# A change to a kernel

A Trainium2 kernel in Tile for eight cores. Each change is traced through the code before it is run; then its result is given, and at the end why.

## The inputs

From the reference program:

~~~python
kernel_name = 'mk_adj_ffn_d2_adj_256_c34b57'
~~~

The reference program's inputs, by name, type and shape, before any split over the cores:

~~~text
x: bfloat16 [3327, 256]
adj: bfloat16 [3327, 3327]
L0_gnn_W: bfloat16 [256, 256]
L0_ffn_Wg: bfloat16 [8, 256]
L0_ffn_bg: bfloat16 [8]
L0_ffn_W1: bfloat16 [8, 1024, 256]
L0_ffn_b1: bfloat16 [8, 1024]
L0_ffn_W2: bfloat16 [8, 256, 1024]
L0_ffn_b2: bfloat16 [8, 256]
L1_gnn_W: bfloat16 [256, 256]
L1_gnn_b: bfloat16 [256]
L1_ffn_ln_w: bfloat16 [256]
L1_ffn_ln_b: bfloat16 [256]
L1_ffn_W: bfloat16 [256, 256]
L1_ffn_b: bfloat16 [256]
~~~

## The kernel

This version passes the check below.

~~~python
import concourse.bass as bass
import concourse.tile as tile
from concourse import mybir
from concourse.masks import make_identity
ACT = mybir.ActivationFunctionType
ALU = mybir.AluOpType
AX = mybir.AxisListType
BF = mybir.dt.bfloat16
HF = mybir.dt.float16
ENG = mybir.EngineType
F32 = mybir.dt.float32
I32 = mybir.dt.int32
N = 3327
NP = 3328
CAP = 160
NS = 8 * CAP
NB = NS // 128
PAD = 3224
L = 416
T = 832
Q = 104
KT = 26
EPS = 1e-5
DSPLIT = 1664
RG = [list(range(8))]
MAGIC = 1594964096.0
K1 = -2.253598286535116
K0 = 2.2827170399537615
FFN_STEP = 3.6
FFN_GROUPS = ((0,), (1,), (2,), (3,))
FFN_ORDER = (
    (-1.171, "vT", 0), (-0.712, "tanh", 0), (-0.594, "I", 0), (0.001, "silu", 0), (0.15, "mean", 0), (0.916, "m2", 0),
    (0.998, "vT", 2), (1.125, "sq", 0), (1.131, "tanh", 2), (1.161, "u", 0), (1.198, "E2", 0), (1.393, "vT", 1),
    (1.422, "x", 0), (1.449, "ev", 0), (1.604, "seed", 0), (1.667, "z", 0), (1.691, "tanh", 1), (1.788, "I", 2),
    (1.887, "I", 1), (1.907, "silu", 2), (2.085, "dg", 0), (2.357, "mean", 2), (2.63, "silu", 1), (2.64, "m2", 2),
    (2.736, "u", 2), (2.788, "sq", 2), (2.801, "E2", 2), (2.801, "m2", 1), (2.834, "mean", 1), (2.921, "ev", 2),
    (2.976, "vT", 3), (2.982, "sq", 1), (2.984, "E2", 1), (3.042, "u", 1), (3.573, "tanh", 3), (3.601, "x", 2),
    (3.696, "I", 3), (3.739, "seed", 2), (3.756, "ev", 1), (3.785, "x", 1), (3.954, "z", 2), (4.061, "seed", 1),
    (4.235, "dg", 2), (4.28, "z", 1), (4.34, "silu", 3), (4.661, "dg", 1), (4.791, "m2", 3), (5.038, "mean", 3),
    (5.199, "sq", 3), (5.442, "E2", 3), (5.458, "u", 3), (5.548, "x", 3), (5.677, "ev", 3), (5.768, "seed", 3),
    (6.09, "z", 3), (6.274, "dg", 3),
)
def input_shard_spec():
    c = ("core_a", "core_b", "hbm")
    return {"L0_ffn_W1": (c, None, None), "L0_ffn_W2": (c, None, None)}
def kernel(tc, ins, outs):
    nc = tc.nc
    V, S_, G_, PE = nc.vector, nc.scalar, nc.gpsimd, nc.tensor
    out = outs[0]
    pid = nc.partition_id()
    off = pid * Q
    off3 = nc.s_assert_within(off + 3 * T - (pid + 1) // 8, 0, N - Q, skip_runtime_bounds_check_because="pid < 8")
    def mm(o, l, r, start, stop):
        PE.matmul(o, l, r, start=start, stop=stop, skip_group_check=True)
    def allgather(dst, src, pattern, **sizes):
        with tc.collective(replica_groups=RG, shared_outs=[dst], sems=1) as cc:
            inc = cc.remote_dma_broadcast_einops(
                dst, src, remote_sem=cc.sems[0], repeat=pattern, sizes=sizes or None)
            cc.wait_inc(cc.sems[0], inc, acquire=[dst])
    with tc.sbuf_pool(name="const", bufs=1) as C:
        S_.preload_act_table_set("silu_and_others")
        xl = C.tile([Q, 4, 256], BF, name="xl")
        x = ins["x"]
        AP_ = tc.sbuf_pool(name="apool", bufs=1)
        A_pool = AP_.__enter__()
        A = A_pool.tile([Q, 4, NP], BF, name="A")
        adj = ins["adj"]
        S_.dma_start(out=xl[:, 0:3, :], in_=x[0:3 * T, :].rearrange("(t c) d -> t c d", c=T)[:, bass.ds(off, Q), :]
                     .rearrange("t q d -> q t d"))
        S_.dma_start(out=xl[:, 3, :], in_=x[bass.ds(off3, Q), :])
        for t in range(4):
            o = off + t * T if t < 3 else off3
            nc.sync.dma_start(out=A[:, t, 0:PAD], in_=adj[bass.ds(o, Q), 0:PAD])
            nc.sync.dma_start(out=A[:, t, PAD + 1:NP], in_=adj[bass.ds(o, Q), PAD:N])
            G_.memset(A[:, t, PAD:PAD + 1], 0.0)
        WP_ = tc.sbuf_pool(name="wraw", bufs=1)
        WP = WP_.__enter__()
        ld = nc.sync.dma_start
        wsm = {}
        wsm["L0_gnn_W"] = WP.tile([128, 2, 256], BF, name="L0_gnn_Ws")
        ld(out=wsm["L0_gnn_W"][:], in_=ins["L0_gnn_W"].rearrange("(b p) d -> p b d", p=128))
        w1s = WP.tile([128, 8, 256], BF, name="w1s")
        w2s = WP.tile([128, 2, 1024], BF, name="w2s")
        ld(out=w1s[:], in_=ins["L0_ffn_W1"][0].rearrange("(b p) d -> p b d", p=128))
        ld(out=w2s[:], in_=ins["L0_ffn_W2"][0].rearrange("(b p) d -> p b d", p=128))
        wg = WP.tile([8, 256], BF, name="wg")
        ld(out=wg[:], in_=ins["L0_ffn_Wg"][:, :])
        bg = C.tile([1, 8], BF, name="bg")
        ld(out=bg[:], in_=ins["L0_ffn_bg"][None, :])
        b1s = WP.tile([64, 128], BF, name="b1s")
        ld(out=b1s[:], in_=ins["L0_ffn_b1"].rearrange("e (b p) -> (e b) p", p=128))
        b2 = C.tile([8, 256], BF, name="b2")
        ld(out=b2[:], in_=ins["L0_ffn_b2"][:, :])
        for nm in ("L1_gnn_W", "L1_ffn_W"):
            wsm[nm] = WP.tile([128, 2, 256], BF, name=nm + "s")
            ld(out=wsm[nm][:], in_=ins[nm].rearrange("(b p) d -> p b d", p=128))
        vec = WP.tile([128, 2, 2], BF, name="vec")
        ld(out=vec[:, 0, :], in_=ins["L1_gnn_b"].rearrange("(h p) -> p h", p=128))
        ld(out=vec[:, 1, :], in_=ins["L1_ffn_ln_b"].rearrange("(h p) -> p h", p=128))
        fb = C.tile([1, 256], BF, name="fb")
        ld(out=fb[:], in_=ins["L1_ffn_b"][None, :])
        lnw = WP.tile([128, 256], BF, name="lnw")
        ld(out=lnw[:], in_=ins["L1_ffn_ln_w"][None, :].broadcast_to([128, 256]))
        ib = C.tile([128, 128], BF, name="ib")
        make_identity(nc, ib[:])
        ih = C.tile([128, 128], HF, name="ih")
        V.tensor_copy(ih[:], ib[:])
        i01 = C.tile([128, 128], HF, name="i01")
        V.tensor_scalar(i01[:], ib[:], 0.01, None, ALU.mult)
        if32 = C.tile([128, 128], F32, name="if32")
        V.tensor_copy(if32[:], ib[:])
        oneb = C.tile([1, 128], BF, name="oneb")
        V.memset(oneb[:], 1.0)
        kc = C.tile([128, 2, 9], F32, name="kc")
        V.memset(kc[:], 0.0)
        V.memset(kc[:, :, 0], 1.0)
        V.memset(kc[:, :, 3], K1)
        V.memset(kc[:, :, 6], K0)
        class Rsqrt:
            def __init__(self, name, rows=Q, W=2, early=False):
                self.rows, self.W = rows, W
                self.sd = C.tile([rows, W, 9], F32, name="sd" + name)
                self.so = C.tile([rows, W, 9], F32, name="so" + name)
                (V if early else G_).memset(self.sd[:], 0.0)
                self.x = self.sd[:, :, 3:9].rearrange("q w (a b) -> q w a b", b=3)[:, :, :, 0]
                self.r = self.so[:, :, 7]
            def wide(self, ap):
                return ap[:, :, None].broadcast_to([self.rows, self.W, 2])
            def run(self):
                self.seed()
                self.scan()
            def seed(self):
                yo = self.sd[:].rearrange("q w (a b) -> q w a b", b=3)[:, :, :, 1:3]
                xi = self.sd[:, :, 3:4, None].broadcast_to([self.rows, self.W, 3, 2])
                V.tensor_scalar(yo.bitcast(I32), xi.bitcast(I32), -0.5, MAGIC, ALU.mult, ALU.add)
            def scan(self):
                f = "q w k -> q (w k)"
                V.tensor_tensor_scan(self.so[:].rearrange(f), self.sd[:].rearrange(f),
                                     kc[:self.rows, 0:self.W, :].rearrange(f), 0.0, ALU.mult, ALU.add)
            def at(self, i):
                return self.so[:, i, 7:8]
        WA = C.tile([128, 8, 4096], BF, name="WA")
        wown = C.tile([128, 4096], BF, name="wown")
        w0T = C.tile([128, 2, 256], BF, name="w0T")
        w1gT = C.tile([128, 2, 256], BF, name="w1gT")
        wfT = WP.tile([128, 2, 256], BF, name="wfT")
        wpT = C.tile([128, 2, 256], HF, name="wpT")
        wgT = C.tile([128, 2, 8], BF, name="wgT")
        b1 = C.tile([128, 64], F32, name="b1")
        cB = C.tile([128, 256], F32, name="cB")
        bcol = C.tile([128, 2], F32, name="bcol")
        AT = C.tile([128, KT, L], BF, name="AT")
        G = [C.tile([128, 13, 258], HF, name=f"G{H}") for H in range(2)]
        Sl = C.tile([Q, 4, 258], HF, name="Sl")
        mv = C.tile([Q, 4, 2], F32, name="mv")
        st = C.tile([Q, 4, 6], F32, name="st")
        dA = C.tile([Q, 4], F32, name="dA")
        dB = C.tile([Q, 4], F32, name="dB")
        dinv = C.tile([Q, 4], F32, name="dinv")
        rd = C.tile([Q, 4], F32, name="rd")
        x1 = C.tile([Q, 4, 256], F32, name="x1")
        rl = C.tile([Q, 4, 256], F32, name="rl")
        yt = C.tile([128, 2, 440], HF, name="yt")
        G_.memset(yt[:, :, 416:440], 0.0)
        srow = C.tile([1, 440], HF, name="srow")
        G_.memset(srow[:], 0.0)
        lT = C.tile([128, 2, 440], HF, name="lT")
        G_.memset(lT[:, :, 416:440], 0.0)
        comb = C.tile([Q, 4, 8], F32, name="comb")
        lh = C.tile([Q, 4, 256], HF, name="lh")
        rln = [Rsqrt(f"ln{H}", early=True) for H in range(2)]
        rdg = [Rsqrt(f"dg{H}", early=True) for H in range(2)]
        def ln_pair(src, H):
            for t in (2 * H, 2 * H + 1):
                V.bn_stats(st[:, t, :], src[:, t, :])
                V.bn_aggr(mv[:, t, :], st[:, t, :])
            V.tensor_scalar(rln[H].x, rln[H].wide(mv[:, 2 * H:2 * H + 2, 1]), EPS, None, ALU.add)
            rln[H].run()
        def share(H, width):
            with tc.collective(replica_groups=RG, shared_outs=[G[H][:]], sems=1) as cc:
                inc = 0
                for i in range(2):
                    inc += cc.remote_dma_broadcast_einops(
                        G[H][64 * i:64 * i + 64, :, 0:width], Sl[:, 2 * H + i, 0:width], remote_sem=cc.sems[0],
                        repeat="R (a b) f -> S (R a) b f", sizes=dict(a=8))
                cc.wait_inc(cc.sems[0], inc, acquire=[G[H][:]])
        PT_ = tc.psum_pool(name="psT", bufs=4)
        PT = PT_.__enter__()
        PS_ = tc.psum_pool(name="psA", bufs=1)
        PS = PS_.__enter__()
        for H in range(2):
            ln_pair(xl, H)
        junk = WP.tile([Q, DSPLIT], BF, name="junk")
        junkP = WP.tile([Q, NP - DSPLIT], BF, name="junkP")
        GRP = ((0, 9), (9, 18), (18, 26))
        hold = {}
        M_ = tc.manual_schedule(engines={ENG.PE, ENG.DVE})
        M_.__enter__()
        def row_sums(t):
            S_.activation(junk[:], A[:, t, 0:DSPLIT], ACT.Copy, accum_out=dA[:, t:t + 1])
            V.tensor_scalar(junkP[:], A[:, t, DSPLIT:NP], 1.0, 0.0, ALU.mult, ALU.add, accum_out=dB[:, t:t + 1])
        def at_transpose(t):
            for g, (k0, k1) in enumerate(GRP):
                pt = PT.tile([128, 9, Q], BF, name="pa", tag="pt")
                for k in range(k0, k1):
                    av = A[:, t, 1664 * (k // 13):1664 * (k // 13) + 1664].rearrange("q (p b) -> q b p", b=13)
                    PE.transpose(pt[:, k - k0, :], av[:, k % 13], ib[:Q, :Q])
                (S_.copy if g == 1 else V.tensor_copy)(AT[:, k0:k1, t * Q:(t + 1) * Q], pt[:, :k1 - k0, :])
        def scaled_rows(H):
            ts = slice(2 * H, 2 * H + 2)
            V.scalar_tensor_tensor(rdg[H].x, rdg[H].wide(dA[:, ts]), 1.0, rdg[H].wide(dB[:, ts]), ALU.add, ALU.add)
            rdg[H].run()
            V.tensor_tensor(rd[:, ts], rln[H].r, rdg[H].r, ALU.mult)
            for u in (2 * H, 2 * H + 1):
                V.tensor_scalar(Sl[:, u, 0:256], xl[:, u, :], mv[:, u, 0:1], rd[:, u:u + 1], ALU.subtract, ALU.mult)
            G_.tensor_copy(Sl[:, ts, 256:258], rdg[H].wide(rdg[H].r))
            G_.tensor_copy(dinv[:, ts], rdg[H].r)
            share(H, 258)
        row_sums(0)
        at_transpose(0)
        row_sums(1)
        scaled_rows(0)
        at_transpose(1)
        row_sums(2)
        at_transpose(2)
        row_sums(3)
        scaled_rows(1)
        at_transpose(3)
        itmp = C.tile([128, 160], I32, name="itmp")
        G_.iota(itmp[:, 0:CAP], [[1, CAP]], base=-2048, channel_multiplier=0)
        iotaS = C.tile([Q, CAP], HF, name="iotaS")
        G_.tensor_copy(iotaS[:], itmp[:Q, 0:CAP])
        itmp2 = C.tile([128, 128], I32, name="itmp2")
        G_.iota(itmp2[:], [[1, 128]], base=0, channel_multiplier=-1)
        U = C.tile([Q, Q], HF, name="U")
        G_.tensor_scalar(U[:], itmp2[:Q, :Q], 0.0, None, ALU.is_gt)
        ones = C.tile([Q, Q], HF, name="ones")
        G_.memset(ones[:], 1.0)
        itmp3 = C.tile([128, NB, 8], I32, name="itmp3")
        G_.iota(itmp3[:], [[128, NB], [-CAP, 8]], base=0, channel_multiplier=1)
        em = C.tile([128, NB, 8], F32, name="em")
        em2 = C.tile([128, NB, 8], F32, name="em2")
        G_.tensor_scalar(em[:], itmp3[:], 0.0, None, ALU.is_ge)
        G_.tensor_scalar(em2[:], itmp3[:], float(CAP), None, ALU.is_lt)
        G_.tensor_tensor(em[:], em[:], em2[:], ALU.mult)
        for i in range(4):
            pt = PT.tile([128, 8, 128], BF, name="pt", tag="pt")
            for j in range(8):
                b = (i % 2) * 8 + j
                if i < 2:
                    PE.transpose(pt[:, j, :], w1s[:, j, i * 128:(i + 1) * 128], ib[:])
                else:
                    PE.transpose(pt[:, j, :], w2s[:, b % 2, (b // 2) * 128:(b // 2 + 1) * 128], ib[:])
            (V.tensor_copy if i % 2 else S_.copy)(
                wown[:, i * 1024:(i + 1) * 1024], pt[:].rearrange("p a b -> p (a b)"))
        allgather(WA[:], wown[:], "R p f -> S p R f")
        mpos = WP.tile([Q, NP // Q], I32, name="mpos")
        G_.iota(mpos[:], [[1, NP // Q]], base=0, channel_multiplier=NP // Q)
        mrow = WP.tile([Q, NP // Q], F32, name="mrow")
        G_.tensor_scalar(mrow[:], mpos[:], float(PAD), None, ALU.is_equal)
        G_.tensor_scalar(mrow[:], mrow[:], -1.0, 1.0, ALU.mult, ALU.add)
        mdram = nc.dram_tensor("mask_dram", [NP], F32)
        G_.dma_start(out=mdram[:].rearrange("(p f) -> p f", p=Q), in_=mrow[:])
        mask = C.tile([Q, 4], F32, name="mask")
        G_.dma_start(out=mask[:], in_=mdram[:].rearrange("(t c) -> t c", t=4)[:, bass.ds(off, Q)].rearrange("t q -> q t"))
        ys = [PS.tile([128, L], F32, name=f"y{h}", tag=f"y{h}") for h in range(2)]
        hsl = (slice(0, 128), slice(128, 256))
        def agg_part(o, H, hs):
            for b in range(13):
                mm(o, G[H][:, b, hs], AT[:, 13 * H + b, :], H == 0 and b == 0, H == 1 and b == 12)
            if H == 0:
                for t in range(4):
                    mm(o[:, t * Q:(t + 1) * Q], Sl[:, t, hs], ih[:Q, :Q], False, False)
        def tr4(dst, src, idt, dt):
            pt = PT.tile([128, 2, 2, 128], dt, name="pw", tag="pt")
            for kh in range(2):
                for ob in range(2):
                    PE.transpose(pt[:, kh, ob, :], src[:, ob, kh * 128:(kh + 1) * 128], idt)
            V.tensor_copy(dst, pt[:].rearrange("p a b c -> p a (b c)"))
        tr4(w0T[:], wsm["L0_gnn_W"], ib[:], BF)
        pt = PT.tile([128, 2, 32], BF, name="pg", tag="pt")
        for kh in range(2):
            PE.transpose(pt[:, kh, 0:8], wg[:, kh * 128:(kh + 1) * 128], ib[:8, :8])
        V.tensor_copy(wgT[:], pt[:, :, 0:8])
        pt = PT.tile([128, 64], BF, name="pb", tag="pt")
        PE.transpose(pt[:], b1s[:], ib[:64, :64])
        V.tensor_copy(b1[:], pt[:])
        wps = WP.tile([128, 2, 256], F32, name="wps")
        wph = WP.tile([128, 2, 256], HF, name="wph")
        rm = WP.tile([128, 2], F32, name="rm")
        V.tensor_copy(bcol[:], vec[:, 0, :])
        for h in range(2):
            V.tensor_tensor(wps[:, h, :], wsm["L1_ffn_W"][:, h, :], lnw[:], ALU.mult)
        V.tensor_reduce(rm[:], wps[:], AX.X, ALU.add)
        V.tensor_scalar(rm[:], rm[:], 1.0 / 256, None, ALU.mult)
        for h in range(2):
            V.tensor_scalar(wph[:, h, :], wps[:, h, :], rm[:, h:h + 1], None, ALU.subtract)
        agg_part(ys[0][:], 0, hsl[0])
        tr4(w1gT[:], wsm["L1_gnn_W"], ib[:], BF)
        tr4(wfT[:], wsm["L1_ffn_W"], ib[:], BF)
        agg_part(ys[1][:], 0, hsl[1])
        tr4(wpT[:], wph, ih[:], HF)
        pc = PT.tile([128, 256], F32, name="pc", tag="pt")
        for kh in range(2):
            mm(pc[:], vec[:, 1, kh:kh + 1].broadcast_to([128, 128]), wfT[:, kh, :], kh == 0, False)
        mm(pc[:], oneb[:, :], fb[:, :], False, True)
        V.tensor_copy(cB[:], pc[:])
        agg_part(ys[0][:], 1, hsl[0])
        V.tensor_copy(yt[:, 0, 0:L], ys[0][:])
        agg_part(ys[1][:], 1, hsl[1])
        V.tensor_copy(yt[:, 1, 0:208], ys[1][:, 0:208])
        S_.copy(yt[:, 1, 208:L], ys[1][:, 208:L])
        M_.__exit__(None, None, None)
        md = C.tile([Q, 4], F32, name="md")
        for H in range(2):
            V.tensor_scalar(md[:, 2 * H:2 * H + 2], rdg[H].sd[:, :, 3], 0.0, None, ALU.is_gt)
        dinv2 = C.tile([Q, 4], F32, name="dinv2")
        V.tensor_tensor(dinv2[:], md[:], dinv[:], ALU.mult)
        V.tensor_tensor(md[:], dinv2[:], mask[:], ALU.mult)
        WP_.__exit__(None, None, None)
        AP_.__exit__(None, None, None)
        MP_ = tc.sbuf_pool(name="moe", bufs=1)
        MP = MP_.__enter__()
        def transpose_rows(src, dst, pool, tag):
            for t in src[1]:
                pt = pool.tile([128, 2, Q], HF, name="ptr", tag=tag)
                for kh in range(2):
                    PE.transpose(pt[:, kh, :], src[0][:, t, kh * 128:(kh + 1) * 128], ih[:Q, :Q])
                S_.copy(dst[:, :, t * Q:(t + 1) * Q], pt[:])
        if True:
            ps_p = []
            for t in range(4):
                p = PT.tile([128, 256], F32, name="p", tag="pt")
                for kh in range(2):
                    mm(p[:], yt[:, kh, t * Q:t * Q + 128], w0T[:, kh, :], kh == 0, kh == 1)
                ps_p.append(p)
            for H in range(2):
                for t in (2 * H, 2 * H + 1):
                    S_.activation(rl[:, t, :], ps_p[t][:Q, :], ACT.Relu, scale=dinv[:, t:t + 1])
                    V.tensor_tensor(x1[:, t, :], rl[:, t, :], xl[:, t, :], ALU.add)
                ln_pair(x1, H)
                for t in (2 * H, 2 * H + 1):
                    V.tensor_scalar(lh[:, t, :], x1[:, t, :], mv[:, t, 0:1], rln[H].at(t % 2), ALU.subtract, ALU.mult)
            for H in range(2):
                transpose_rows((lh, (2 * H, 2 * H + 1)), lT, PT, "pt")
            ps = PS.tile([1, L], F32, name="ps", tag="y0")
            for k in range(KT):
                mm(ps[:], G[k // 13][:, k % 13, 256:257], AT[:, k, :], k == 0, False)
            for t in range(4):
                mm(ps[:, t * Q:(t + 1) * Q], Sl[:, t, 256:257], ih[:Q, :Q], False, t == 3)
            V.tensor_copy(srow[:, 0:L], ps[:])
        PS_.__exit__(None, None, None)
        PT_.__exit__(None, None, None)
        PG_ = tc.psum_pool(name="psG", bufs=2)
        PG = PG_.__enter__()
        PO_ = tc.psum_pool(name="psO", bufs=1)
        PO = PO_.__enter__()
        gs = C.tile([Q, 4, 8], F32, name="gs")
        m8 = C.tile([Q, 4, 8], F32, name="m8")
        p = PG.tile([128, 4, 8], F32, name="pg2", tag="p")
        for t in range(4):
            for kh in range(2):
                mm(p[:, t, :], lT[:, kh, t * Q:t * Q + 128], wgT[:, kh, :], t == 0 and kh == 0, False)
            mm(p[:, t, :], oneb[:, :], bg[:, :], False, True)
        V.tensor_copy(gs[:], p[:Q])
        for t in range(4):
            V.max(m8[:, t, :], gs[:, t, :])
        sel = C.tile([Q, 4, 8], HF, name="sel")
        V.tensor_tensor(sel[:], gs[:], m8[:, :, 1:2].broadcast_to([Q, 4, 8]), ALU.is_ge)
        pr = PG.tile([Q, 40], F32, name="pr", tag="p")
        mm(pr[:, 0:32], U[:], sel[:].rearrange("q t e -> q (t e)"), True, False)
        for t in range(4):
            mm(pr[:, 8 * t + 8:40], ones[:], sel[:, t:t + 1, :].broadcast_to([Q, 4 - t, 8]), False, t == 3)
        slot = C.tile([Q, 4, 8], F32, name="slot")
        V.scalar_tensor_tensor(slot[:].rearrange("q t e -> q (t e)"), sel[:].rearrange("q t e -> q (t e)"), -2048.0,
                               pr[:, 0:32], ALU.mult, ALU.add)
        P = MP.tile([Q, 4, NS], HF, name="P")
        PTs = MP.tile([128, NB, 440], HF, name="PTs")
        G_.memset(PTs[:, :, 416:440], 0.0)
        xg = MP.tile([128, 2, NS], HF, name="xg")
        yT = MP.tile([128, 2, NS], HF, name="yT")
        yS = MP.tile([128, NB, 256], HF, name="yS")
        wsl = MP.tile([128, NB], F32, name="wsl")
        hT = [MP.tile([128, 8, CAP], HF, name=f"hT{i}") for i in range(2)]
        df = MP.tile([Q, 4], F32, name="df")
        th = MP.tile([Q, 4], F32, name="th")
        g12 = MP.tile([Q, 2, 4], F32, name="g12")
        c2 = MP.tile([Q, 4, 8], F32, name="c2")
        lt1 = MP.tile([Q, 4, 8], F32, name="lt1")
        ch = MP.tile([Q, 4, 8], HF, name="ch")
        cov = MP.tile([Q, 4, 8], F32, name="cov")
        chT = MP.tile([8, 440], HF, name="chT")
        G_.memset(chT[:], 0.0)
        cmax = C.tile([1, 1], F32, name="cmax")
        cint = C.tile([1, 1], I32, name="cint")
        def build(e):
            for t in range(4):
                eng = G_ if e > 1 and t == 3 else V
                eng.tensor_scalar(P[:, t, e * CAP:(e + 1) * CAP], iotaS[:], slot[:, t, e:e + 1], None, ALU.is_equal)
        def gather(c0, c1, early=False):
            for kh in range(2):
                pt = PG.tile([128, 512], F32, name="pgx", tag="p")
                for t in range(4):
                    mm(pt[:, 0:c1 - c0], lh[:, t, kh * 128:(kh + 1) * 128], P[:, t, c0:c1], t == 0, t == 3)
                (V.tensor_copy if kh and not early else S_.copy)(xg[:, kh, c0:c1], pt[:, 0:c1 - c0])
        def combine():
            V.tensor_tensor(df[:], m8[:, :, 1], m8[:, :, 0], ALU.subtract)
            S_.activation(th[:], df[:], ACT.Tanh, scale=0.5)
            V.tensor_scalar(g12[:, 0, :], th[:], -0.5, 0.5, ALU.mult, ALU.add)
            V.tensor_scalar(g12[:, 1, :], th[:], 0.5, 0.5, ALU.mult, ALU.add)
            b8 = lambda ap: ap.broadcast_to([Q, 4, 8])
            V.tensor_tensor(lt1[:], gs[:], b8(m8[:, :, 0:1]), ALU.is_lt)
            V.tensor_tensor(c2[:], lt1[:], sel[:], ALU.mult)
            V.tensor_tensor(c2[:], c2[:], b8(g12[:, 1, :, None]), ALU.mult)
            V.tensor_tensor(comb[:], gs[:], b8(m8[:, :, 0:1]), ALU.is_equal)
            V.tensor_tensor(comb[:], comb[:], b8(g12[:, 0, :, None]), ALU.mult)
            V.tensor_tensor(comb[:], comb[:], c2[:], ALU.add)
            V.tensor_copy(ch[:], comb[:])
            V.tensor_reduce(cmax[:], pr[0:1, 32:40], AX.X, ALU.max)
            V.tensor_copy(cint[:], cmax[:])
            V.scalar_tensor_tensor(cov[:], slot[:], float(CAP - 2048), comb[:], ALU.is_ge, ALU.mult)
        def combine_T():
            pt = PG.tile([128, 4, Q], HF, name="pct", tag="p")
            for t in range(4):
                PE.transpose(pt[:8, t, :], ch[:, t, :], ih[:Q, :Q])
            V.tensor_copy(chT[:, 0:L], pt[:8].rearrange("p t q -> p (t q)"))
        acc = [PO.tile([128, 2, 256], F32, name=f"acc{i}") for i in range(2)]
        def b2_term():
            for t in range(4):
                mm(acc[t // 2][:, t % 2, :], chT[:, t * Q:t * Q + 128], b2[:, :], t % 2 == 0, False)
        def slot_rows(b):
            bs = slice(b * 128, b * 128 + 128)
            pt = PG.tile([128, 4, Q], HF, name="ppt", tag="p")
            for t in range(4):
                PE.transpose(pt[:, t, :], P[:, t, bs], ih[:Q, :Q])
            (V.tensor_copy if b % 2 else S_.copy)(PTs[:, b, 0:L], pt[:].rearrange("p t q -> p (t q)"))
            pw = PG.tile([128, 8], F32, name="pwt", tag="p")
            for t in range(4):
                mm(pw[:], P[:, t, bs], ch[:, t, :], t == 0, t == 3)
            wj = MP.tile([128, 8], F32, name=f"wj{b}")
            V.tensor_tensor_reduce(wj[:], pw[:], em[:, b, :], 1.0, 0.0, ALU.mult, ALU.add, wsl[:, b:b + 1])
        with tc.psum_pool(name="psH", bufs=3) as PH, tc.psum_pool(name="psY", bufs=1) as PY:
            def hidden(e):
                h = hT[e % 2]
                for g0, g1 in ((0, 3), (3, 6), (6, 8)):
                    ph = PH.tile([128, 3, CAP], F32, name="ph", tag="ph")
                    for hb in range(g0, g1):
                        for kh in range(2):
                            c0 = kh * 1024 + hb * 128
                            mm(ph[:, hb - g0, :], WA[:, e, c0:c0 + 128], xg[:, kh, e * CAP:(e + 1) * CAP],
                               hb == g0 and kh == 0, kh == 1)
                    for hb in range(g0, g1):
                        bc = b1[:, e * 8 + hb:e * 8 + hb + 1]
                        if hb % 2 and e:
                            V.tensor_scalar(h[:, hb, :], ph[:, hb - g0, :], bc, 0.0, ALU.add, ALU.max)
                        else:
                            S_.activation(h[:, hb, :], ph[:, hb - g0, :], ACT.Relu, bias=bc)
            def out_T(e):
                h = hT[e % 2]
                py = PY.tile([128, 2, CAP], F32, name="py", tag="py")
                for dh in range(2):
                    for hb in range(8):
                        c0 = 2048 + hb * 256 + dh * 128
                        mm(py[:, dh, :], WA[:, e, c0:c0 + 128], h[:, hb, :], dh == 0 and hb == 0, hb == 7)
                S_.copy(yT[:, :, e * CAP:(e + 1) * CAP], py[:])
            def out_rows(b):
                pt = PG.tile([128, 2, 128], HF, name="pyt", tag="p")
                for dh in range(2):
                    PE.transpose(pt[:, dh, :], yT[:, dh, b * 128:(b + 1) * 128], ih[:])
                V.tensor_scalar(yS[:, b, :], pt[:].rearrange("p a c -> p (a c)"), wsl[:, b:b + 1], None, ALU.mult)
            def scatter(b):
                for t in range(4):
                    mm(acc[t // 2][:, t % 2, :], PTs[:, b, t * Q:t * Q + 128], yS[:, b, :], False, b == NB - 1)
            done = lambda e: (e + 1) * CAP // 128
            M_ = tc.manual_schedule(engines={ENG.PE, ENG.DVE})
            M_.__enter__()
            for e in range(8):
                build(e)
            combine()
            gather(0, 3 * CAP, True)
            rows_done = t_done = s_done = 0
            for i in range(11):
                if i < 8:
                    hidden(i)
                if i == 0:
                    gather(3 * CAP, 6 * CAP)
                if i == 1:
                    gather(6 * CAP, NS)
                    combine_T()
                    b2_term()
                if 0 <= i - 1 < 8:
                    out_T(i - 1)
                if 0 <= i - 1:
                    lim = done(min(i - 1, 7))
                    while rows_done < lim:
                        slot_rows(rows_done)
                        rows_done += 1
                if i >= 3:
                    while s_done < t_done:
                        scatter(s_done)
                        s_done += 1
                if i >= 2:
                    lim = done(min(i - 2, 7))
                    while t_done < lim:
                        out_rows(t_done)
                        t_done += 1
            M_.__exit__(None, None, None)
            assert s_done == NB
            for H in range(2):
                V.tensor_tensor(x1[:, 2 * H:2 * H + 2, :], acc[H][:Q], x1[:, 2 * H:2 * H + 2, :], ALU.add)
        PO_.__exit__(None, None, None)
        PG_.__exit__(None, None, None)
        cval = nc.values_load(cint[0:1, 0:1], min_val=0, max_val=L)
        with tc.If(cval > CAP):
            hbuf = [MP.tile([128, 440], HF, name=f"hb{i}") for i in range(2)]
            for hbt in hbuf:
                G_.memset(hbt[:, 416:440], 0.0)
            with tc.psum_pool(name="psH2", bufs=2) as PH, tc.psum_pool(name="psY2", bufs=2) as PY:
                for e in range(8):
                    y = [PY.tile([128, 2, 256], F32, name=f"ye{i}", tag=f"ye{i}") for i in range(2)]
                    for hb in range(8):
                        ph = PH.tile([128, L], F32, name="phd", tag="ph")
                        for kh in range(2):
                            c0 = kh * 1024 + hb * 128
                            mm(ph[:], WA[:, e, c0:c0 + 128], lT[:, kh, 0:L], kh == 0, kh == 1)
                        hcur = hbuf[hb % 2]
                        bc = b1[:, e * 8 + hb:e * 8 + hb + 1]
                        S_.activation(hcur[:, 0:L], ph[:], ACT.Relu, bias=bc)
                        w2 = WA[:, e, 2048 + hb * 256:2048 + (hb + 1) * 256]
                        for t in range(4):
                            mm(y[t // 2][:, t % 2, :], hcur[:, t * Q:t * Q + 128], w2,
                               hb == 0 and t % 2 == 0, hb == 7)
                    for t in range(4):
                        V.scalar_tensor_tensor(x1[:, t, :], y[t // 2][:Q, t % 2, :], cov[:, t, e:e + 1],
                                               x1[:, t, :], ALU.mult, ALU.add)
        MP_.__exit__(None, None, None)
        FP_ = tc.sbuf_pool(name="ffn", bufs=1)
        FP = FP_.__enter__()
        us = [FP.tile([128, 256], HF, name=f"us{c}") for c in range(4)]
        v0 = [FP.tile([Q, 256], HF, name=f"v0{c}") for c in range(4)]
        dg = [FP.tile([128, Q], HF, name=f"dg{c}") for c in range(4)]
        tt = [FP.tile([128, 2, Q], HF, name=f"t{c}") for c in range(4)]
        mt = [FP.tile([128, 2, 128], HF, name=f"m{c}") for c in range(4)]
        ms = [FP.tile([128, 2, 128], HF, name=f"ms{c}") for c in range(4)]
        xc = FP.tile([Q, 4, 256], F32, name="xc")
        ob = FP.tile([Q, 4, 256], BF, name="ob")
        og = [FP.tile([Q, 8, 256], BF, name=f"og{c}") for c in range(4)]
        mone = FP.tile([128, 1], HF, name="mone")
        G_.memset(mone[:], 1.0 / 256)
        sq = [FP.tile([Q, 2], F32, name=f"sq{g}") for g in range(4)]
        rv = [Rsqrt(f"v{g}", W=1) for g in range(4)]
        for c in range(4):
            G_.memset(mt[c][:], 0.0)
            G_.memset(ms[c][:], 0.0)
            G_.memset(dg[c][96:128, :], 1.0)
            G_.tensor_copy(us[c][96:128, :], cB[96:128, :])
        qrow = C.tile([1, 256], HF, name="qrow")
        wS = C.tile([128, 2, 256], HF, name="wS")
        rsm = C.tile([Q, 4], F32, name="rsm")
        PS_ = tc.psum_pool(name="psA2", bufs=1)
        PS = PS_.__enter__()
        PB_ = tc.psum_pool(name="psB2", bufs=4)
        PB = PB_.__enter__()
        ys = [PS.tile([128, L], F32, name=f"z{h}", tag=f"y{h}") for h in range(2)]
        for H in range(2):
            ts = slice(2 * H, 2 * H + 2)
            ln_pair(x1, H)
            V.tensor_tensor(rd[:, ts], rln[H].r, md[:, ts], ALU.mult)
            for t in (2 * H, 2 * H + 1):
                V.tensor_scalar(Sl[:, t, 0:256], x1[:, t, :], mv[:, t, 0:1], rd[:, t:t + 1], ALU.subtract, ALU.mult)
            share(H, 256)
        for H in range(2):
            ts = slice(2 * H, 2 * H + 2)
            V.tensor_tensor(rsm[:, ts], rln[H].r, mask[:, ts], ALU.mult)
            for t in (2 * H, 2 * H + 1):
                V.tensor_scalar(lh[:, t, :], x1[:, t, :], mv[:, t, 0:1], rsm[:, t:t + 1], ALU.subtract, ALU.mult)
            transpose_rows((lh, (2 * H, 2 * H + 1)), lT, PB, "p")
        M_ = tc.manual_schedule(engines={ENG.PE, ENG.DVE, ENG.Activation})
        M_.__enter__()
        zst = C.tile([128, 2, 6], F32, name="zst")
        zmv = C.tile([128, 2, 2], F32, name="zmv")
        for h in range(2):
            zt = PB.tile([128, L], F32, name=f"zt{h}", tag="p")
            for kh in range(2):
                mm(zt[:], w1gT[:, kh, h * 128:(h + 1) * 128], lT[:, kh, 0:L], kh == 0, kh == 1)
            V.bn_stats(zst[:, h, :], zt[:])
            V.bn_aggr(zmv[:, h, :], zst[:, h, :])
        zall = C.tile([128, 8, 4], F32, name="zall")
        allgather(zall[:], zmv[:].rearrange("p a b -> p (a b)"), "R p f -> S p R f")
        agg_part(ys[0][:], 0, hsl[0])
        agg_part(ys[1][:], 0, hsl[1])
        agg_part(ys[0][:], 1, hsl[0])
        zv = zall[:].rearrange("p r (h s) -> p h s r", s=2)
        e2 = C.tile([128, 2, 8], F32, name="e2")
        sm = C.tile([128, 2], F32, name="sm")
        sqz = C.tile([128, 2], F32, name="sqz")
        vr = C.tile([128, 2], F32, name="vr")
        rz = Rsqrt("z", rows=128)
        V.tensor_tensor(e2[:], zv[:, :, 0, :], zv[:, :, 0, :], ALU.mult)
        V.tensor_tensor(e2[:], e2[:], zv[:, :, 1, :], ALU.add)
        V.tensor_reduce(sm[:], zv[:, :, 0, :], AX.X, ALU.add)
        V.tensor_reduce(sqz[:], e2[:], AX.X, ALU.add)
        V.tensor_scalar(sm[:], sm[:], float(L) / N, None, ALU.mult)
        V.tensor_tensor(vr[:], sm[:], sm[:], ALU.mult)
        V.tensor_scalar(vr[:], vr[:], -float(N) / (N - 1), None, ALU.mult)
        V.scalar_tensor_tensor(vr[:], sqz[:], float(L) / (N - 1), vr[:], ALU.mult, ALU.add)
        V.tensor_scalar(rz.x, rz.wide(vr[:]), 0.0, None, ALU.max)
        rz.run()
        istd = C.tile([128, 2], F32, name="istd")
        V.tensor_tensor(istd[:], rz.r, rz.sd[:, :, 3], ALU.mult)
        V.tensor_scalar(istd[:], istd[:], 1e-6, None, ALU.add)
        V.reciprocal(istd[:], istd[:])
        V.tensor_tensor(sm[:], sm[:], bcol[:], ALU.add)
        V.tensor_tensor(sm[:], bcol[:], sm[:], ALU.subtract)
        V.tensor_tensor(sm[:], sm[:], istd[:], ALU.mult)
        pi = PS.tile([128, 256], F32, name="pi")
        pq = PS.tile([128, 256], F32, name="pq")
        for h in range(2):
            mm(pi[:, h * 128:(h + 1) * 128], istd[:, h:h + 1].broadcast_to([128, 128]), if32[:], h == 0, True)
            mm(pq[:, h * 128:(h + 1) * 128], sm[:, h:h + 1].broadcast_to([128, 128]), if32[:], h == 0, True)
        for kh in range(2):
            V.tensor_tensor(wS[:, kh, :], pi[:], w1gT[:, kh, :], ALU.mult)
        S_.copy(qrow[:], pq[0:1, :])
        S_.copy(yt[:, 0, 0:L], ys[0][:])
        agg_part(ys[1][:], 1, hsl[1])
        V.tensor_copy(yt[:, 1, 0:208], ys[1][:, 0:208])
        S_.copy(yt[:, 1, 208:L], ys[1][:, 208:L])
        pp = [PB.tile([128, 256], F32, name=f"p3{t}", tag="p") for t in range(4)]
        for t in range(4):
            mm(pp[t][:], srow[:, t * Q:t * Q + 128], qrow[:], True, False)
            mm(pp[t][:], yt[:, 0, t * Q:t * Q + 128], wS[:, 0, :], False, False)
        for t in range(4):
            mm(pp[t][:], yt[:, 1, t * Q:t * Q + 128], wS[:, 1, :], False, True)
        seq = []
        for t in range(4):
            seq += [(2.4 * t, lambda t=t: V.scalar_tensor_tensor(
                        x1[:, t, :], pp[t][:Q, :], dinv2[:, t:t + 1], x1[:, t, :], ALU.mult, ALU.add)),
                    (2.4 * t + 1, lambda t=t: V.bn_stats(st[:, t, :], x1[:, t, :])),
                    (2.4 * t + 2, lambda t=t: V.bn_aggr(mv[:, t, :], st[:, t, :])),
                    (2.4 * t + 2.7, lambda t=t: V.tensor_scalar(
                        rv[t].x, rv[t].wide(mv[:, t:t + 1, 1]), EPS, None, ALU.add)),
                    (2.4 * t + 3.3, lambda t=t: rv[t].seed()),
                    (2.4 * t + 3.9, lambda t=t: rv[t].scan()),
                    (2.4 * t + 4.5, lambda t=t: V.tensor_scalar(
                        v0[t][:], x1[:, t, :], mv[:, t, 0:1], rv[t].at(0), ALU.subtract, ALU.mult))]
        for _, f in sorted(seq, key=lambda a: a[0]):
            f()
        M_.__exit__(None, None, None)
        PB_.__exit__(None, None, None)
        PS_.__exit__(None, None, None)
        for c in range(4):
            G_.tensor_tensor(xc[:, c, :], x1[:, c, :], cB[:Q, :], ALU.add)
        with tc.psum_pool(name="psF", bufs=1) as PF:
            vk = [PF.tile([128, 512], F32, name=f"vk{c}") for c in range(4)]
            ukt = [PF.tile([128, 512], F32, name=f"uk{c}") for c in range(2)]
            uk = [ukt[c % 2][:, 256 * (c // 2):256 * (c // 2) + 256] for c in range(4)]
            mk = [PF.tile([128, 512], F32, name=f"mk{c}") for c in range(2)]
            def f_vT(it, c):
                for h in range(2):
                    hs = slice(h * 128, h * 128 + 128)
                    o = vk[c][:, h * Q:(h + 1) * Q]
                    if it == 0:
                        mm(o, v0[c][:, hs], ih[:Q, :Q], h == 0, False)
                    else:
                        mm(o, us[c][0:105, hs], dg[c][0:105, :], h == 0, False)
            def f_tanh(it, c):
                S_.activation(tt[c][:].rearrange("p h q -> p (h q)"), vk[c][:, 0:2 * Q], ACT.Tanh)
            def f_I(it, c):
                mm(vk[c][:, 0:2 * Q], i01[:], tt[c][:].rearrange("p h q -> p (h q)"), False, True)
            def f_silu(it, c):
                S_.activation(mt[c][:, :, 0:Q], vk[c][:, 0:2 * Q].rearrange("p (h q) -> p h q", h=2), ACT.Silu)
            def f_m2(it, c):
                V.tensor_tensor(ms[c][:, :, 0:Q], mt[c][:, :, 0:Q], mt[c][:, :, 0:Q], ALU.mult)
            def f_mean(it, c):
                for h in range(2):
                    mm(mk[c % 2][:, c // 2:c // 2 + 1], mt[c][:, h, :], mone[:], h == 0, h == 1)
            def f_E2(it, c):
                for h in range(2):
                    mm(vk[c][:, 208:209], ms[c][:, h, :], mone[:], False, h == 1)
            def f_u(it, c):
                for h in range(2):
                    mm(uk[c], mt[c][:, h, :], wpT[:, h, :], h == 0, h == 1)
            def f_ev(it, c):
                if it == 29:
                    return
                if 'AAAA'[c] == "A":
                    S_.copy(us[c][0:Q, :], uk[c][0:Q, :])
                else:
                    V.tensor_copy(us[c][0:Q, :], uk[c][0:Q, :])
            def f_sq(it, g):
                S_.square(sq[g][:, 0:1], mk[g % 2][:Q, g // 2:g // 2 + 1])
            def f_x(it, g):
                V.scalar_tensor_tensor(rv[g].x, vk[g][:Q, 208:209, None].broadcast_to([Q, 1, 2]), EPS,
                                       sq[g][:, 0:1, None].broadcast_to([Q, 1, 2]), ALU.add, ALU.subtract)
            def f_seed(it, g):
                rv[g].seed()
            def f_z(it, g):
                rv[g].scan()
            def f_dg(it, c):
                r = rv[c].at(0)
                if it < 29:
                    V.tensor_scalar(dg[c][0:Q, :], ih[:Q, :Q], r, None, ALU.mult)
                else:
                    V.scalar_tensor_tensor(ob[:, c, :], uk[c][0:Q, :], r, xc[:, c, :], ALU.mult, ALU.add)
            steps = dict(vT=f_vT, tanh=f_tanh, I=f_I, silu=f_silu, m2=f_m2, mean=f_mean, E2=f_E2, u=f_u,
                         ev=f_ev, sq=f_sq, x=f_x, seed=f_seed, z=f_z, dg=f_dg)
            with tc.manual_schedule():
                for _, it, kind, j in sorted((it * FFN_STEP + t, it, k, j) for it in range(30) for t, k, j in FFN_ORDER):
                    steps[kind](it, j)
            last = [j for _, k, j in sorted(FFN_ORDER) if k == "dg"]
            with tc.collective(replica_groups=RG, shared_outs=[og[c][:] for c in range(4)], sems=4) as cc:
                incs = [cc.remote_dma_broadcast_einops(og[c][:], ob[:, c, :], remote_sem=cc.sems[i],
                                                       repeat="R q f -> S q R f") for i, c in enumerate(last)]
                for i, c in enumerate(last):
                    cc.wait_inc(cc.sems[i], incs[i], acquire=[og[c][:]])
            for i, c in enumerate(last):
                dma = (nc.sync if i % 2 == 0 else S_).dma_start
                if c < 3:
                    dma(out=out[c * T:(c + 1) * T, :].rearrange("(R q) d -> q R d", q=Q), in_=og[c][:])
                else:
                    dma(out=out[c * T:PAD, :].rearrange("(R q) d -> q R d", q=Q), in_=og[c][:, 0:7, :])
                    dma(out=out[PAD:N, :], in_=og[c][1:Q, 7, :])
        FP_.__exit__(None, None, None)
~~~

## The check

Each version is built for the chip and then run in the instruction-level simulator with its race detector on. The run must end, and the outputs must be finite and agree with the reference within bounds. A version can fail by a data race, a semaphore race, a deadlock, NaN or inf, wrong values, a read of memory that it has not written, or a refusal by the build. The simulator fills memory that was never written with NaN and refuses most reads of bytes that still belong to an earlier tile. Tile gives a tile its slot at its first write; tiles of one tag take their slots in the order in which the code first writes them, while other ready work may be reordered; a deadlock over slots is found when the kernel is built.

## Change 1, to the kernel above

~~~diff
--- before.py
+++ after.py
@@ -101,6 +101,15 @@
         ld(out=fb[:], in_=ins["L1_ffn_b"][None, :])
         lnw = WP.tile([128, 256], BF, name="lnw")
         ld(out=lnw[:], in_=ins["L1_ffn_ln_w"][None, :].broadcast_to([128, 256]))
+        mpos = WP.tile([Q, NP // Q], I32, name="mpos")
+        G_.iota(mpos[:], [[1, NP // Q]], base=0, channel_multiplier=NP // Q)
+        mrow = WP.tile([Q, NP // Q], F32, name="mrow")
+        G_.tensor_scalar(mrow[:], mpos[:], float(PAD), None, ALU.is_equal)
+        G_.tensor_scalar(mrow[:], mrow[:], -1.0, 1.0, ALU.mult, ALU.add)
+        mdram = nc.dram_tensor("mask_dram", [NP], F32)
+        ld(out=mdram[:].rearrange("(p f) -> p f", p=Q), in_=mrow[:])
+        mask = C.tile([Q, 4], F32, name="mask")
+        ld(out=mask[:], in_=mdram[:].rearrange("(t c) -> t c", t=4)[:, bass.ds(off, Q)].rearrange("t q -> q t"))
         ib = C.tile([128, 128], BF, name="ib")
         make_identity(nc, ib[:])
         ih = C.tile([128, 128], HF, name="ih")
@@ -184,6 +193,8 @@
                         G[H][64 * i:64 * i + 64, :, 0:width], Sl[:, 2 * H + i, 0:width], remote_sem=cc.sems[0],
                         repeat="R (a b) f -> S (R a) b f", sizes=dict(a=8))
                 cc.wait_inc(cc.sems[0], inc, acquire=[G[H][:]])
+        PG_ = tc.psum_pool(name="psG", bufs=2)
+        PG = PG_.__enter__()
         PT_ = tc.psum_pool(name="psT", bufs=4)
         PT = PT_.__enter__()
         PS_ = tc.psum_pool(name="psA", bufs=1)
@@ -254,15 +265,6 @@
             (V.tensor_copy if i % 2 else S_.copy)(
                 wown[:, i * 1024:(i + 1) * 1024], pt[:].rearrange("p a b -> p (a b)"))
         allgather(WA[:], wown[:], "R p f -> S p R f")
-        mpos = WP.tile([Q, NP // Q], I32, name="mpos")
-        G_.iota(mpos[:], [[1, NP // Q]], base=0, channel_multiplier=NP // Q)
-        mrow = WP.tile([Q, NP // Q], F32, name="mrow")
-        G_.tensor_scalar(mrow[:], mpos[:], float(PAD), None, ALU.is_equal)
-        G_.tensor_scalar(mrow[:], mrow[:], -1.0, 1.0, ALU.mult, ALU.add)
-        mdram = nc.dram_tensor("mask_dram", [NP], F32)
-        G_.dma_start(out=mdram[:].rearrange("(p f) -> p f", p=Q), in_=mrow[:])
-        mask = C.tile([Q, 4], F32, name="mask")
-        G_.dma_start(out=mask[:], in_=mdram[:].rearrange("(t c) -> t c", t=4)[:, bass.ds(off, Q)].rearrange("t q -> q t"))
         ys = [PS.tile([128, L], F32, name=f"y{h}", tag=f"y{h}") for h in range(2)]
         hsl = (slice(0, 128), slice(128, 256))
         def agg_part(o, H, hs):
@@ -310,70 +312,99 @@
         agg_part(ys[1][:], 1, hsl[1])
         V.tensor_copy(yt[:, 1, 0:208], ys[1][:, 0:208])
         S_.copy(yt[:, 1, 208:L], ys[1][:, 208:L])
+        ps = PS.tile([1, L], F32, name="ps", tag="y0")
+        left = list(range(KT + 4))
+        def s_rows(n):
+            for _ in range(n):
+                k = left.pop(0)
+                if k < KT:
+                    mm(ps[:], G[k // 13][:, k % 13, 256:257], AT[:, k, :], k == 0, False)
+                else:
+                    t = k - KT
+                    mm(ps[:, t * Q:(t + 1) * Q], Sl[:, t, 256:257], ih[:Q, :Q], False, t == 3)
+        def row_transpose(t, pool, tag):
+            pt = pool.tile([128, 2, Q], HF, name="ptr", tag=tag)
+            for kh in range(2):
+                PE.transpose(pt[:, kh, :], lh[:, t, kh * 128:(kh + 1) * 128], ih[:Q, :Q])
+            (V.tensor_copy if t == 2 else S_.copy)(lT[:, :, t * Q:(t + 1) * Q], pt[:])
+        nmr = C.tile([Q, 4], F32, name="nmr")
+        gs = C.tile([Q, 4, 8], F32, name="gs")
+        m8 = C.tile([Q, 4, 8], F32, name="m8")
+        sel = C.tile([Q, 4, 8], HF, name="sel")
+        slot = C.tile([Q, 4, 8], F32, name="slot")
+        ps_p = []
+        for t in range(4):
+            p = PT.tile([128, 256], F32, name="p", tag="pt")
+            for kh in range(2):
+                mm(p[:], yt[:, kh, t * Q:t * Q + 128], w0T[:, kh, :], kh == 0, kh == 1)
+            ps_p.append(p)
+        for t in range(4):
+            S_.activation(rl[:, t, :], ps_p[t][:Q, :], ACT.Relu, scale=dinv[:, t:t + 1])
+            (V if t < 2 else G_).tensor_tensor(x1[:, t, :], rl[:, t, :], xl[:, t, :], ALU.add)
+        def norm_rows(H):
+            t0, t1 = 2 * H, 2 * H + 1
+            V.scalar_tensor_tensor(nmr[:, t1:t1 + 1], mv[:, t1, 0:1], -1.0, rln[H].at(1), ALU.mult, ALU.mult)
+            S_.activation(lh[:, t1, :], x1[:, t1, :], ACT.Identity, bias=nmr[:, t1:t1 + 1], scale=rln[H].at(1))
+            V.tensor_scalar(lh[:, t0, :], x1[:, t0, :], mv[:, t0, 0:1], rln[H].at(0), ALU.subtract, ALU.mult)
+        def stats(t):
+            V.bn_stats(st[:, t, :], x1[:, t, :])
+        def agg_stats(H):
+            for t in (2 * H, 2 * H + 1):
+                V.bn_aggr(mv[:, t, :], st[:, t, :])
+            V.tensor_scalar(rln[H].x, rln[H].wide(mv[:, 2 * H:2 * H + 2, 1]), EPS, None, ALU.add)
+        stats(0)
+        stats(1)
+        agg_stats(0)
+        stats(2)
+        rln[0].seed()
+        stats(3)
+        rln[0].scan()
+        norm_rows(0)
+        agg_stats(1)
+        rln[1].run()
+        norm_rows(1)
+        s_rows(12)
+        def gate(H):
+            p = PG.tile([128, 2, 8], F32, name="pg2", tag="p")
+            for t in (2 * H, 2 * H + 1):
+                for kh in range(2):
+                    mm(p[:Q, t % 2, :], lT[:, kh, t * Q:t * Q + Q], wgT[:, kh, :], t % 2 == 0 and kh == 0, False)
+                mm(p[:Q, t % 2, :], oneb[:, :Q], bg[:, :], False, True)
+            hs = slice(2 * H, 2 * H + 2)
+            if H == 0:
+                V.tensor_copy(gs[:, hs, :], p[:Q])
+            src = gs[:, hs, :] if H == 0 else p[:Q]
+            for t in range(2):
+                V.max(m8[:, 2 * H + t, :], src[:, t, :])
+            V.tensor_tensor(sel[:, hs, :], src, m8[:, hs, 1:2].broadcast_to([Q, 2, 8]), ALU.is_ge)
+            if H == 1:
+                V.tensor_copy(gs[:, hs, :], p[:Q])
+        row_transpose(0, PT, "pt")
+        row_transpose(1, PT, "pt")
+        s_rows(4)
+        gate(0)
+        s_rows(2)
+        row_transpose(2, PT, "pt")
+        row_transpose(3, PT, "pt")
+        s_rows(4)
+        gate(1)
+        s_rows(len(left))
+        S_.copy(srow[:, 0:L], ps[:])
+        pr = PG.tile([Q, 40], F32, name="pr", tag="p")
+        mm(pr[:, 0:32], U[:], sel[:].rearrange("q t e -> q (t e)"), True, False)
+        for t in range(4):
+            mm(pr[:, 8 * t + 8:40], ones[:], sel[:, t:t + 1, :].broadcast_to([Q, 4 - t, 8]), False, t == 3)
+        V.scalar_tensor_tensor(slot[:].rearrange("q t e -> q (t e)"), sel[:].rearrange("q t e -> q (t e)"), -2048.0,
+                               pr[:, 0:32], ALU.mult, ALU.add)
         M_.__exit__(None, None, None)
-        md = C.tile([Q, 4], F32, name="md")
-        for H in range(2):
-            V.tensor_scalar(md[:, 2 * H:2 * H + 2], rdg[H].sd[:, :, 3], 0.0, None, ALU.is_gt)
-        dinv2 = C.tile([Q, 4], F32, name="dinv2")
-        V.tensor_tensor(dinv2[:], md[:], dinv[:], ALU.mult)
-        V.tensor_tensor(md[:], dinv2[:], mask[:], ALU.mult)
+        PS_.__exit__(None, None, None)
+        PT_.__exit__(None, None, None)
         WP_.__exit__(None, None, None)
         AP_.__exit__(None, None, None)
         MP_ = tc.sbuf_pool(name="moe", bufs=1)
         MP = MP_.__enter__()
-        def transpose_rows(src, dst, pool, tag):
-            for t in src[1]:
-                pt = pool.tile([128, 2, Q], HF, name="ptr", tag=tag)
-                for kh in range(2):
-                    PE.transpose(pt[:, kh, :], src[0][:, t, kh * 128:(kh + 1) * 128], ih[:Q, :Q])
-                S_.copy(dst[:, :, t * Q:(t + 1) * Q], pt[:])
-        if True:
-            ps_p = []
-            for t in range(4):
-                p = PT.tile([128, 256], F32, name="p", tag="pt")
-                for kh in range(2):
-                    mm(p[:], yt[:, kh, t * Q:t * Q + 128], w0T[:, kh, :], kh == 0, kh == 1)
-                ps_p.append(p)
-            for H in range(2):
-                for t in (2 * H, 2 * H + 1):
-                    S_.activation(rl[:, t, :], ps_p[t][:Q, :], ACT.Relu, scale=dinv[:, t:t + 1])
-                    V.tensor_tensor(x1[:, t, :], rl[:, t, :], xl[:, t, :], ALU.add)
-                ln_pair(x1, H)
-                for t in (2 * H, 2 * H + 1):
-                    V.tensor_scalar(lh[:, t, :], x1[:, t, :], mv[:, t, 0:1], rln[H].at(t % 2), ALU.subtract, ALU.mult)
-            for H in range(2):
-                transpose_rows((lh, (2 * H, 2 * H + 1)), lT, PT, "pt")
-            ps = PS.tile([1, L], F32, name="ps", tag="y0")
-            for k in range(KT):
-                mm(ps[:], G[k // 13][:, k % 13, 256:257], AT[:, k, :], k == 0, False)
-            for t in range(4):
-                mm(ps[:, t * Q:(t + 1) * Q], Sl[:, t, 256:257], ih[:Q, :Q], False, t == 3)
-            V.tensor_copy(srow[:, 0:L], ps[:])
-        PS_.__exit__(None, None, None)
-        PT_.__exit__(None, None, None)
-        PG_ = tc.psum_pool(name="psG", bufs=2)
-        PG = PG_.__enter__()
         PO_ = tc.psum_pool(name="psO", bufs=1)
         PO = PO_.__enter__()
-        gs = C.tile([Q, 4, 8], F32, name="gs")
-        m8 = C.tile([Q, 4, 8], F32, name="m8")
-        p = PG.tile([128, 4, 8], F32, name="pg2", tag="p")
-        for t in range(4):
-            for kh in range(2):
-                mm(p[:, t, :], lT[:, kh, t * Q:t * Q + 128], wgT[:, kh, :], t == 0 and kh == 0, False)
-            mm(p[:, t, :], oneb[:, :], bg[:, :], False, True)
-        V.tensor_copy(gs[:], p[:Q])
-        for t in range(4):
-            V.max(m8[:, t, :], gs[:, t, :])
-        sel = C.tile([Q, 4, 8], HF, name="sel")
-        V.tensor_tensor(sel[:], gs[:], m8[:, :, 1:2].broadcast_to([Q, 4, 8]), ALU.is_ge)
-        pr = PG.tile([Q, 40], F32, name="pr", tag="p")
-        mm(pr[:, 0:32], U[:], sel[:].rearrange("q t e -> q (t e)"), True, False)
-        for t in range(4):
-            mm(pr[:, 8 * t + 8:40], ones[:], sel[:, t:t + 1, :].broadcast_to([Q, 4 - t, 8]), False, t == 3)
-        slot = C.tile([Q, 4, 8], F32, name="slot")
-        V.scalar_tensor_tensor(slot[:].rearrange("q t e -> q (t e)"), sel[:].rearrange("q t e -> q (t e)"), -2048.0,
-                               pr[:, 0:32], ALU.mult, ALU.add)
         P = MP.tile([Q, 4, NS], HF, name="P")
         PTs = MP.tile([128, NB, 440], HF, name="PTs")
         G_.memset(PTs[:, :, 416:440], 0.0)
@@ -391,6 +422,8 @@
         cov = MP.tile([Q, 4, 8], F32, name="cov")
         chT = MP.tile([8, 440], HF, name="chT")
         G_.memset(chT[:], 0.0)
+        md = C.tile([Q, 4], F32, name="md")
+        dinv2 = C.tile([Q, 4], F32, name="dinv2")
         cmax = C.tile([1, 1], F32, name="cmax")
         cint = C.tile([1, 1], I32, name="cint")
         def build(e):
@@ -477,7 +510,12 @@
             for e in range(8):
                 build(e)
             combine()
-            gather(0, 3 * CAP, True)
+            for H in range(2):
+                V.tensor_scalar(md[:, 2 * H:2 * H + 2], rdg[H].sd[:, :, 3], 0.0, None, ALU.is_gt)
+            V.tensor_tensor(dinv2[:], md[:], dinv[:], ALU.mult)
+            V.tensor_tensor(md[:], dinv2[:], mask[:], ALU.mult)
+            gather(0, CAP, True)
+            gather(CAP, 3 * CAP, True)
             rows_done = t_done = s_done = 0
             for i in range(11):
                 if i < 8:
@@ -574,7 +612,8 @@
             V.tensor_tensor(rsm[:, ts], rln[H].r, mask[:, ts], ALU.mult)
             for t in (2 * H, 2 * H + 1):
                 V.tensor_scalar(lh[:, t, :], x1[:, t, :], mv[:, t, 0:1], rsm[:, t:t + 1], ALU.subtract, ALU.mult)
-            transpose_rows((lh, (2 * H, 2 * H + 1)), lT, PB, "p")
+            for t in (2 * H, 2 * H + 1):
+                row_transpose(t, PB, "p")
         M_ = tc.manual_schedule(engines={ENG.PE, ENG.DVE, ENG.Activation})
         M_.__enter__()
         zst = C.tile([128, 2, 6], F32, name="zst")
~~~

### Trace

1. The hunks in order.
 - Hunk 1: the `mpos`/`mrow`/`mdram`/`mask` block moves up before `ib`; its two DMAs go from `G_` to `ld` (the sync queue).
 - Hunk 2: `PG` (2 banks, tag "p") opens before `PT` and `PS`.
 - Hunk 3: the old mask block goes.
 - Hunk 4: the first projection, norm, `ps`, gate and `pr`/`slot` enter the manual block for PE and DVE. New names: `s_rows`, `row_transpose`, `nmr`, `norm_rows`, `stats`, `agg_stats`, `gate`. Some adds go to `G_`, one norm per pair goes to ScalarE, and the old copies of this work go.
 - Hunk 5: `md` and `dinv2` become late tiles.
 - Hunk 6: their writes follow `combine()`, and the first gather splits at `CAP`.
 - Hunk 7: the second layer calls `row_transpose(t, PB, "p")`.

2. Mask block: are all operands written before use? `iota` fills `mpos`, two `G_.tensor_scalar` calls fill `mrow` [104, 32], then `ld(out=mdram...)` stores 3328 fp32. There is no cast, so the sync queue is legal; the Trainium skill ties cast and accumulate to GpSimd. The second `ld` views `mdram` as [4, 832] and reads columns off..off+104; off ends at 7*104 = 728, and 728+104 = 832, in bounds. `bass.ds(o, Q)`, with `o = off + t * T`, already appears on `nc.sync` for `adj`, so the register exists there.

3. Does the store to `mdram` land before the load? The DMA page says two DMAs on one queue are not ordered and the second must wait for the first's completion semaphore. Both name the `mdram` tensor, and the dependency tracking makes that wait from the overlapping write and read. The move changes the queue, not the tensors. The tracking of this DRAM tensor is the one thing the printed lines do not show directly; it is residual risk. Could the sync queue stall forever on `mrow`? The `G_` work ahead is memsets, `iota` and `tensor_scalar`, none of which needs a later sync load. No cycle.

4. PSUM space. First phase: PG 2, PT 4, PS y0 and y1 2, total 8 of 8. The largest PT tile is `pa`, 9*104*2 = 1872 B, one bank. After `PS_` and `PT_` exit, PG 2 + PO 2 (`acc`, 2*256*4 = 2048 B each) + PH 3 + PY 1 = 8. Exit order: PS, PT, later PO, PG; within PSUM this is last in, first out. SBUF growth is only `nmr`, 16 B of data.

5. Slots of tag "pt". `ps_p` takes four slots; earlier holders, such as `pc`, are read by `V.tensor_copy(cB[:], pc[:])` earlier in DVE order. The four `ptr` tiles then need `ps_p[0..3]` released, which needs only the four Relu activations. These read `dinv`, written from `rdg` long before. Could ScalarE be stuck behind something that needs a `ptr`? The engine is not in this manual block's set, and its later work depends on these Relus, not the reverse. It resolves.

6. Slot y0. `ps` first writes at `s_rows(12)`; `ys[0]` is last read by `V.tensor_copy(yt[:, 0, 0:L], ys[0][:])`, earlier on DVE. So PE waits for a copy that waits for nothing after it.

7. `s_rows` by hand: `left` has 30 entries. The calls take 12, 4, 2, 4, leaving 8 for `s_rows(len(left))`. k = 0 starts the group; k = 25 is the last AT row; 26..29 add `Sl` rows to 104-column pieces, all accumulating on set bits. Transposes and gate matmuls between them clear bits in other banks (PT, PG), so `ps` keeps its bits. `S_.copy(srow[:, 0:L], ps[:])` follows the 30th matmul by data dependence.

8. DVE order in the norms. `stats(0)`, `stats(1)`, `agg_stats(0)` write `rln[0].x`; `stats(2)` waits for the `G_` add of x1 row 2, which waits for its Relu. That Relu does not depend on DVE after the `yt` copies. `rl`, `xl` and `x1` are SBUF, so GpSimd is legal. `seed` precedes `scan`, which precedes `norm_rows(0)`. `agg_stats(1)` follows `stats(3)`, then `run`. `nmr` is -mean*r, and Identity computes r*x1 - mean*r, the same as subtract then multiply apart from rounding. Bias and scale are [104,1] fp32 pointers in SBUF, legal on ScalarE.

9. Does the Identity rounding harm routing? `lh` is fp16 either way, so some elements can shift by one fp16 step; a near-tie between the second and third score could flip a row. This is small and not certain to matter.

10. `gate(0)`: `p` [128, 2, 8]. t=0, kh=0 starts and clears the bank on four quadrants (M = 104 rounds to 128). t=1, kh=0 has no start; its columns 8..15 are clear, so it overwrites, then accumulates. The bias adds `oneb[:, :Q]` by `bg`. Only `p[:Q]` is read, so rows 104..127 stay unwritten and unread. Is `lT` written over t*Q..t*Q+Q? `row_transpose(0)` and `(1)` do so before. `gate(1)` reads `p` directly in `V.max` and in `tensor_tensor` with `m8`: one PSUM input each, legal. In `gate(1)`, `gs` is copied last, and that copy is read only by `combine`.

11. DVE against PE order at `row_transpose(2)`: its copy is on DVE, after `gate(0)`'s DVE work and before `gate(1)`'s. PE has the same order: gate(0) matmuls, transposes 2 and 3, gate(1). Neither waits on a later item of the other.

12. PG slots: gate0, gate1, `pr`. `pr` reuses gate0's slot after its DVE reads. `combine()` still reads `pr[0:1, 32:40]`; gather(0, 160) takes gate1's slot, and a later tile takes `pr`'s. That waits for `combine`, which precedes any DVE work needing gather results. `combine`'s Tanh on ScalarE needs only `df`. No loop.

13. Gather split: widths 160 and 320, both at most 512; together they cover 0..480, as before. `hidden(0)` reads columns 0..160.

14. `md`, `dinv2`: `rdg[H].sd[:, :, 3]` is still the degree, since nothing rewrites `rdg`. They are written before the second layer's `md[:, ts]` and `dinv2` reads. `mask` is loaded.

15. Freed memory: `WP_` exits after the manual block, and `mrow`, `xl` and `w0T` users are either done or in `C`. `transpose_rows` has no remaining call; the second layer uses `row_transpose` with PB's four slots, and `lT`'s new bytes wait for old readers by tracking.

16. Weighing: no certain fault turns up. The riskiest new access is the load of `mask` from `mdram` on the sync queue, closed by the tracked dependency on `mdram`; next is the rounding in `lh`. The forecast is a pass.

Verdict before the run: it passes the check (chance of passing: 85 in 100).

### Result

The version passed the check.

## Why change 1 passed

A near version read memory that it had not written, or went out of bounds:

~~~text
concourse.bass_interp.WorkerFailure: Worker process crashed during simulation: 1 (exit code 1), 2 (exit code 1), 5 (exit code 1), 6 (exit code 1), 8 (exit code 1)
Worker 1 raised RuntimeError: Attempt to read data for sbuf tensor lT_204 (id: 53) accessed memory that's partially uninitialized
(The other workers' errors are in this exception's `raised`, and on stderr.)
~~~

From that version to this one:

~~~diff
--- before.py
+++ after.py
@@ -369,6 +369,6 @@
             for t in (2 * H, 2 * H + 1):
                 for kh in range(2):
-                    mm(p[:, t % 2, :], lT[:, kh, t * Q:t * Q + 128], wgT[:, kh, :], t % 2 == 0 and kh == 0, False)
-                mm(p[:, t % 2, :], oneb[:, :], bg[:, :], False, True)
+                    mm(p[:Q, t % 2, :], lT[:, kh, t * Q:t * Q + Q], wgT[:, kh, :], t % 2 == 0 and kh == 0, False)
+                mm(p[:Q, t % 2, :], oneb[:, :Q], bg[:, :], False, True)
             hs = slice(2 * H, 2 * H + 2)
             if H == 0:
~~~

The weakest place is `gate(0)`. It now runs while `lT` is only partly filled. Before it come the `G_.memset` of columns 416:440 and `row_transpose(0)` and `row_transpose(1)`, which fill columns 0..207. `row_transpose(2)` and `row_transpose(3)` follow it in the manual PE order.

The line that keeps it right is `mm(p[:Q, t % 2, :], lT[:, kh, t * Q:t * Q + Q], ...)`. For t = 0 and 1 it reads columns 0..103 and 104..207, all written.

The near version read `lT[:, kh, t * Q:t * Q + 128]`. At t = 1 that is columns 104..231, so 208..231, 24 columns, had no writer yet. The message names `lT_204` as "partially uninitialized"; it prints no instruction, but the repair changes no other read of `lT`, so it is that read. At t = 0 the slice 0..127 is safe. In `gate(1)`, t = 2 gives 208..335 and t = 3 gives 312..439, both written by then.

The passing kernel before the change used the same 128-wide slice safely, because `transpose_rows` had filled all four row blocks first.

The deciding rule, no read of unwritten memory, is the check's, and the message reports it. The extra columns would feed only rows 104..127 of `p`, which `p[:Q]` leaves unread, so harm on a chip is unlikely from the code (not run).

The trace in hindsight. Step 10 decided it: it asked "Is `lT` written over t*Q..t*Q+Q?" and closed that with the two transposes before `gate(0)`. It did not add that 128 columns at t = 1 would reach column 231, past the written 207. Step 16 ranked the `mask` load as the riskiest access; the near run points to the `lT` read instead.

One detail is false: step 4 calls `pa` the largest PT tile, but the [128, 8, 128] bf16 tile `pt` takes 8*128*2 = 2048 B. That still fits one bank, so the total of 8 banks stands.

The result settles, in the simulator, the doubts left open in step 3 (the store and load of `mdram`) and step 9 (rounding in `lh` for these inputs). Step 3 rested partly on tracking that the printed lines do not show.

To carry over. When a matmul moves ahead of some of the copies that fill its operand, compute the last column each slice reads, padding included, and compare it with what has been written by that point. A slice widened from 104 to 128 is safe only while the next block, or the zeroed tail, is already there.
